# A change to a kernel

A Trainium2 kernel in raw Bass for eight cores. Each change is traced through the code before it is run; then its result is given, and at the end why.

## The inputs

The reference program's inputs, by name, type and shape, before any split over the cores:

~~~text
L0_attn_x: float32 [8, 2048, 2048]
L0_attn_w_project: float32 [6144, 2048]
L0_attn_w_out: float32 [2048, 2048]
L0_ffn_base_w: float32 [2048, 2048]
L0_ffn_base_b: float32 [2048]
L0_ffn_router_w: float32 [8, 2048]
L0_ffn_router_b: float32 [8]
L0_ffn_lora_A: float32 [8, 2048, 16]
L0_ffn_lora_B: float32 [8, 16, 2048]
L1_attn_rms_w: float32 [2048]
L1_attn_A_w: float32 [2048, 2048]
L1_attn_A_b: float32 [2048]
L1_attn_B_w: float32 [2048, 2048]
L1_attn_Ca_w: float32 [2048, 2048]
L1_attn_Cb_w: float32 [2048, 2048]
L1_attn_D_w: float32 [2048, 2048]
L1_attn_out_w: float32 [2048, 2048]
L1_attn_out_b: float32 [2048]
L1_ffn_gate_up_packed: int32 [11264, 256]
L1_ffn_gate_up_scales: float16 [16, 11264]
L1_ffn_down_packed: int32 [2048, 704]
L1_ffn_down_scales: float16 [44, 2048]
~~~

## The kernel

This version passes the check below. Parts that the changes do not touch are left out, as marked.

~~~python
import numpy as np
import ml_dtypes
import concourse.bass as bass
import concourse.mybir as mybir
from concourse.bass_utils import run_bass_kernel_spmd
F32 = mybir.dt.float32
BF16 = mybir.dt.bfloat16
F16 = mybir.dt.float16
I16 = mybir.dt.int16
U16 = mybir.dt.uint16
U32 = mybir.dt.uint32
AL = mybir.AluOpType
# ... lines 13 to 15 left out
D = 2048
T = 2048
TH = 1024
NCH = 16
NH = 16
# ... lines 21 to 23 left out
IH = 5632
GUO = 11264
NGC = 44
# ... lines 27 to 74 left out
class KB:
    def __init__(self, nc):
# ... lines 77 to 82 left out
        base = (nc.sbuf_base + 31) // 32 * 32
# ... lines 84 to 86 left out
    def sem(self, name):
        if name not in self.sems:
            g = self.nc.semaphore(name)
            h = g.__enter__()
            self._semctx.append(g)
            self.sems[name] = h
            self.cnt[name] = 0
        return self.sems[name]
    def inc(self, instr, name, k=1):
        instr.then_inc(self.sem(name), k)
        self.cnt[name] += k
        if k >= 16 and k % 16 == 0:
            self.dma_sems.add(name)
        return self.cnt[name]
    def n(self, name):
        self.sem(name)
        return self.cnt[name]
    def w(self, eng, name, val):
        if val > 0:
            eng.wait_ge(self.sem(name), val)
    def dinc(self, instr, name, idx, k=16):
        self.inc(instr, f"{name}_{idx % 2}", k)
    def dw(self, eng, name, idx, k=16):
        eng.wait_ge(self.sem(f"{name}_{idx % 2}"), k * (idx // 2 + 1))
    def dwfull(self, eng, name, total0, total1):
        self.w(eng, f"{name}_0", total0)
        self.w(eng, f"{name}_1", total1)
    def vop(self, instr, name="vch"):
        return self.inc(instr, name, 1)
    def vwait(self, eng, name="vch"):
        self.w(eng, name, self.n(name))
    def sb(self, name, shape, dt):
        nb = 1
        for s in shape[1:]:
            nb *= s
        nb *= _DTSIZE[dt]
        nb = (nb + 31) // 32 * 32
        for idx, (lo, hi) in enumerate(self.freelist):
            if hi - lo >= nb:
                self.freelist[idx] = (lo + nb, hi)
                if lo + nb == hi:
                    self.freelist.pop(idx)
                self.live[name] = (lo, lo + nb)
                used = sum(b - a for (a, b) in (v for v in self.live.values()))
                self.hwm = max(self.hwm, used)
                return self.nc.alloc_sbuf_tensor_at(name, shape, dt, offset=lo)
        raise MemoryError(f"arena OOM for {name} need {nb} free={self.freelist}")
# ... lines 134 to 145 left out
    def ps(self, name, shape, dt=F32):
        g = self.nc.psum_tensor(name, shape, dt)
# ... lines 148 to 153 stand in the diff
        self.units = [("gu", wb, sl) for wb in range(4) for sl in range(22)] + \
                     [("dn", wb, sl) for wb in range(11) for sl in range(4)]
        self.nu = len(self.units)
        self.ld_i = self.vec_i = self.st_i = 0
        self.ins = ins
        self.scr = scr
# ... lines 160 to 164 left out
    def _src(self, u):
        kind, wb, sl = u
        if kind == "gu":
            return (self.ins["gu16"][wb, :, sl * 512:(sl + 1) * 512],
                    self.ins["gusc"][wb, :, sl * 512:(sl + 1) * 512])
        return (self.ins["dn16"][wb, :, sl * 512:(sl + 1) * 512],
                self.ins["dnsc"][wb, :, sl * 512:(sl + 1) * 512])
    def pump_sync(self, eng, n, lag=2):
        kb = self.kb
        for _ in range(n):
            progressed = False
            while self.st_i < self.nu and (self.st_i <= self.ld_i - lag or self.ld_i >= self.nu):
                self._store(eng)
                progressed = True
            if self.ld_i < self.nu:
                i = self.ld_i
                kb.w(eng, "dq_v", (i - 1) * 2)
                pk_src, sc_src = self._src(self.units[i])
                kb.dinc(eng.dma_start(out=self.pk[i % 2][:], in_=pk_src), "dq_ld", i)
                kb.dinc(eng.dma_start(out=self.sc[i % 2][:], in_=sc_src), "dq_ld", i)
                self.ld_i += 1
                progressed = True
            if not progressed:
# ... lines 188 to 206 stand in the diff
        for _ in range(n):
            if self.vec_i >= self.nu:
                return
            i = self.vec_i
            kb.dw(v, "dq_ld", i, 32)
            words = self.pk[i % 2][:].bitcast(U32)
            S = self.sc[i % 2]
            for p in range(2):
                kb.w(v, "dq_v", 2 * i + p)
                for q in range(2):
                    jp = 2 * p + q
                    if jp < 3:
                        kb.vop(v.tensor_scalar(self.mag[q][:], words, 9 - 4 * jp, 0x0E000E00,
                                               AL.logical_shift_left, AL.bitwise_and))
                        kb.vop(v.tensor_scalar(self.sgn[q][:], words, 12 - 4 * jp, 0x80008000,
                                               AL.logical_shift_left, AL.bitwise_and))
                    else:
                        kb.vop(v.tensor_scalar(self.mag[q][:], words, 3, 0x0E000E00,
                                               AL.logical_shift_right, AL.bitwise_and))
                        kb.vop(v.tensor_single_scalar(self.sgn[q][:], words, 0x80008000, AL.bitwise_and))
                base = kb.n("vch") - 4
                for q in range(2):
# ... lines 229 to 235 stand in the diff
                    w = v.tensor_tensor(ob, self.mag[q][:].bitcast(F16), S[:], AL.mult)
                    if q == 0:
# ... lines 238 to 255 left out
ATT_NEXP = [1 if all(qs == 0 for (_, qs, _) in rec) else len(rec) for (_, rec) in ATT_GROUPS]
ATT_CUMEXP = np.cumsum(ATT_NEXP).tolist()
ATT_QLAST = {}
for _gi, (_qq, _) in enumerate(ATT_GROUPS):
# ... lines 260 to 267 stand in the diff
    total = 12 * 16 + 4
    first_of_block = [gi for gi in range(ATT_NG) if gi == 0 or ATT_GROUPS[gi - 1][0] != ATT_GROUPS[gi][0]]
# ... lines 270 to 272 left out
    for k, gi in enumerate(rest):
        out[gi] = left * (k + 1) // len(rest) - left * k // len(rest)
    steps = []
    for n, (kind, b) in enumerate(ITEMS):
# ... lines 277 to 282 left out
    for gi in range(ATT_NG):
# ... lines 284 to 292 left out
    for n, (kind, b) in enumerate(ROUTER):
# ... lines 294 to 306 left out
def build_program(upto=99):
    nc = bass.Bass("TRN2", target_bir_lowering=False)
    ins = {}
    ins["xT"] = nc.dram_tensor("xT", [D, T], F32, kind="ExternalInput").ap()
    ins["xtok"] = nc.dram_tensor("xtok", [T, D], F32, kind="ExternalInput").ap()
    ins["wqkv"] = nc.dram_tensor("wqkv", [NH, NCH, 128, 384], F32, kind="ExternalInput").ap()
    for nm in ["woT", "baseT", "OwT", "AwT", "BwT", "CawT", "CbwT", "DwT"]:
        ins[nm] = nc.dram_tensor(nm, [NCH, 128, NCH * 128], F32, kind="ExternalInput").ap()
    for nm, shape in [("base_b", [128, NCH]), ("A_b", [128, NCH]), ("out_b", [128, NCH]),
                      ("rms_w", [128, NCH]), ("routerT", [128, NCH * EE]),
                      ("router_b", [EE, 1]), ("aallT", [128, NCH * ER]), ("ballT", [ER, D])]:
        ins[nm] = nc.dram_tensor(nm, shape, F32, kind="ExternalInput").ap()
    ins["gu16"] = nc.dram_tensor("gu16", [4, 128, GUO], I16, kind="ExternalInput").ap()
    ins["gusc"] = nc.dram_tensor("gusc", [4, 128, GUO], F16, kind="ExternalInput").ap()
    ins["dn16"] = nc.dram_tensor("dn16", [11, 128, D], I16, kind="ExternalInput").ap()
    ins["dnsc"] = nc.dram_tensor("dnsc", [11, 128, D], F16, kind="ExternalInput").ap()
    out = nc.dram_tensor("x2T", [D, T], F32, kind="ExternalOutput").ap()
    scr = {
# ... lines 325 to 332 stand in the diff
    negtri_np = np.where(np.arange(128)[:, None] <= np.arange(128)[None, :], 0.0, -1e9).astype(BF).view(np.uint16)
    emap_np = np.zeros((EE, ER), BF)
# ... lines 335 to 340 left out
    kb = KB(nc)
    sb, free = kb.sb, kb.free
# ... lines 343 to 350 left out
    CN2K = sb("CN2K", [128, 1], F32)
    BBH = sb("BBH", [128, NCH], F32)
    OBH = sb("OBH", [128, NCH], F32)
    ABH = sb("ABH", [128, NCH], F32)
# ... lines 355 to 361 left out
    dq = DQ(kb, ins, scr)
    blockg = nc.Block()
    block = blockg.__enter__()
    @block.gpsimd
    def _(g):
        for tile, val in [(ONESF, 1.0), (ONESB, 1.0), (CEXPS, RSQ_HD),
                          (CEXPB, EXP_BIAS), (CN2K, 1.0 / D)]:
            kb.inc(g.memset(tile[:], val), "inim", 1)
        for dst, src in [(BBH[:], ins["base_b"]), (OBH[:], ins["out_b"]),
                         (ABH[:], ins["A_b"]), (RWH[:], ins["rms_w"]),
                         (RBH[:], ins["router_b"]), (BAL[:], ins["ballT"]),
                         (AAL[:], ins["aallT"]), (RTW[:], ins["routerT"])]:
            kb.inc(g.dma_start(out=dst, in_=src), "ini", 16)
        kb.inc(g.dma_start(out=IDENT[:].bitcast(U16), in_=c_ident.ap()), "ini", 16)
        kb.inc(g.dma_start(out=IDENTF[:], in_=c_identf.ap()), "ini", 16)
        kb.inc(g.dma_start(out=NEGT[:].bitcast(U16), in_=c_neg.ap()), "ini", 16)
        kb.inc(g.dma_start(out=EMAP[:].bitcast(U16), in_=c_emap.ap()), "ini", 16)
    INI = kb.n("ini")
    INIM = kb.n("inim")
    QT = [sb(f"QT{i}", [128, T], BF16) for i in range(2)]
    KT = [sb(f"KT{i}", [128, T], BF16) for i in range(2)]
    VTF = [sb(f"VTF{i}", [128, T], BF16) for i in range(2)]
    VX = [sb(f"VX{i}", [128, 512], BF16) for i in range(2)]
# ... lines 385 to 390 left out
    p_hi = kb.ps("p_hi", [128, 2048], F32)
    p_m1 = p_hi[:, 0:512]
    p_m2 = p_hi[:, 512:1024]
    p_tr = p_hi[:, 1024:1536].bitcast(BF16)
    p_st = p_hi[:, 1536:2048]
# ... lines 396 to 399 left out
    def xt_bank(tt, half):
        k = (tt % 2) * 2 + half
# ... lines 402 to 444 stand in the diff
        t.wait_ge(kb.sem("ini"), INI)
        t.wait_ge(kb.sem("inim"), INIM)
        for tt in range(NCH + 4):
            if tt < NCH:
                t.wait_ge(kb.sem("xnk"), tt + 1)
                for half in range(2):
                    kb.w(t, "xte", 2 * (tt - 2) + half + 1)
                    for j in range(8):
                        c = half * 8 + j
                        i = t.transpose(xt_bank(tt, half)[:, j * 128:(j + 1) * 128],
# ... lines 455 to 464 stand in the diff
            for half in range(2):
                s.wait_ge(kb.sem("xth"), 2 * tt + half + 1)
                kb.inc(s.activation(xn_block(tt, half),
                                    xt_bank(tt, half).rearrange("p (c t) -> p c t", t=128), AF.Copy), "xte", 1)
        for tt in range(NCH):
            s.wait_ge(kb.sem("rcv"), tt + 1)
            kb.inc(s.activation(RST[tt % 2][:, 0:1], RST[tt % 2][:, 1:2], AF.Sqrt), "rst", 1)
# ... lines 472 to 481 stand in the diff
            kb.w(sync, "xnk", tt - 2)
            kb.inc(sync.dma_start(out=XTK[tt % 3][:], in_=ins["xtok"][tt * 128:(tt + 1) * 128, :]),
                   f"xtl_{tt % 3}", 16)
        dq.pump_sync(sync, 2, lag=99)
        dq.pump_sync(sync, 4)
    @block.vector
    def _(v):
        def stats(tt):
# ... lines 490 to 497 left out
            kb.vop(v.tensor_scalar(RST[tt % 2][:, 0:1], STM[tt % 2][:, 1:2], 1e-5, None, AL.add, AL.bypass))
            kb.vwait(v)
            kb.inc(v.reciprocal(RST[tt % 2][:, 1:2], RST[tt % 2][:, 0:1]), "rcv", 1)
        def normalise(tt):
            v.wait_ge(kb.sem("rst"), tt + 1)
            kb.w(v, "xth", 2 * (tt - 1))
            kb.inc(v.tensor_scalar(XNK[tt % 2][:], XTK[tt % 3][:], STM[tt % 2][:, 0:1], RST[tt % 2][:, 0:1],
                                   AL.subtract, AL.mult), "xnk", 1)
        for tt in range(NCH):
            stats(tt)
# ... lines 508 to 514 stand in the diff
        EB = [sb(f"EB{i}", [128, 1024], BF16) for i in range(2)]
        RD = sb("RD", [128, 512], F32)
        free("QT0", "KT0", "VTF0", "VX0", "VX1", "WQH0", "WQH1")
# ... lines 518 to 528 left out
        def per_token(col):
# ... lines 530 to 536 left out
        def router_step(t, n, c):
            kind, b = ROUTER[n]
            if c <= 0:
                if n < 2:
                    t.wait_ge(kb.sem("qe"), 16 * NH)
# ... lines 542 to 583 left out
        def top2_gates(v):
# ... lines 585 to 591 left out
            kb.vop(v.scalar_tensor_tensor(LGT[:], LGT[:], -1e9, LGD[:], AL.mult, AL.add))
# ... lines 593 to 595 left out
            kb.vop(v.tensor_tensor(by_token(LGT), by_token(LGD), per_token(m2), AL.is_ge))
            kb.vwait(v)
            v.wait_ge(kb.sem("gex"), 1)
            kb.vop(v.tensor_tensor(LGT[:], LGT[:], EL8[:], AL.mult))
# ... lines 600 to 603 left out
            kb.vwait(v)
            kb.inc(v.tensor_tensor(by_token(G2D), by_token(LGT), per_token(inv), AL.mult), "gts", 1)
        @block.gpsimd
# ... lines 607 to 613 stand in the diff
                    kb.dinc(g.dma_start(out=dst, in_=src), "wq", h, 16)
        @block.tensor
        def _(t):
# ... lines 617 to 623 stand in the diff
                def s_group(gi):
                    qq, rec = ATT_GROUPS[gi]
                    if gi >= 2:
                        t.wait_ge(kb.sem("exf"), base_exp + ATT_CUMEXP[gi - 2])
                    elif h > 0:
                        t.wait_ge(kb.sem("exf"), base_exp)
                    half = (gi % 2) * 1024
                    for kti, (kt, qs, dg) in enumerate(rec):
                        lo = half + kti * 512 + qs
                        i = t.matmul(p_big[:, lo: half + (kti + 1) * 512],
                                     KT[h % 2][:, kt * 128:(kt + 1) * 128],
                                     QT[h % 2][:, qq * 512 + qs:(qq + 1) * 512],
                                     start=True, stop=(dg is None))
                        if dg is not None:
                            i = t.matmul(p_big[:, lo:lo + 128], IDENT[:], NEGT[:], start=False, stop=True)
                    kb.inc(i, "sgr", 1)
                def do_group(gi):
# ... lines 641 to 647 stand in the diff
                    for kti, (kt, qs, dg) in enumerate(rec):
                        st = first and kti == 0
# ... lines 650 to 653 left out
                        i = t.matmul(p_m1[:, qs:512], VTF[h % 2][:, kt * 128:(kt + 1) * 128],
                                     EB[gi % 2][:, kti * 512 + qs:(kti + 1) * 512],
                                     start=st, stop=last)
                    kb.inc(i, "oco", 1)
                for gi in range(ATT_NG):
# ... lines 659 to 668 stand in the diff
            for n, c in RFILL[ATT_NG]:
                router_step(t, n, c)
        @block.scalar
        def _(s):
            s.wait_ge(kb.sem("ini"), INI)
            s.wait_ge(kb.sem("inim"), INIM)
            for h in range(NH):
                base_exp = h * ATT_TOTEXP
                base_grp = h * ATT_NG
                for gi, (qq, rec) in enumerate(ATT_GROUPS):
# ... lines 679 to 686 left out
                    else:
                        for kti, (kt, qs, dg) in enumerate(rec):
                            i = s.activation(EB[gi % 2][:, kti * 512 + qs:(kti + 1) * 512],
# ... lines 690 to 700 stand in the diff
        def _(v):
            for h in range(NH):
# ... lines 703 to 705 left out
                for gi in range(ATT_NG + 1):
                    if gi in BLOCK_END:
# ... lines 708 to 712 left out
                        i = v.scalar_tensor_tensor(OA[:, h * T + qq * 512:h * T + (qq + 1) * 512],
                                                   p_m1, 1.0, RD[:], AL.mult, AL.mult)
# ... lines 715 to 723 left out
        def _(sync):
            dq.pump_sync(sync, 58)
    if upto >= 2:
# ... lines 727 to 747 left out
        def _(g):
            for oc in range(NCH):
                if oc < 2:
                    g.wait_ge(kb.sem("qp"), 16 * NH)
                else:
                    kb.w(g, "ept", 2 * (oc - 1))
                kb.inc(g.dma_start(out=WPA[oc % 2][:], in_=ins["baseT"][oc]), f"wp2_{oc % 2}", 16)
                kb.inc(g.dma_start(out=WPB[oc % 2][:], in_=ins["woT"][oc]), f"wp2_{oc % 2}", 16)
        @block.tensor
        def _(t):
            t.wait_ge(kb.sem("exf"), NH * ATT_TOTEXP)
            for oc in range(NCH):
                kb.dw(t, "wp2", oc, 32)
                for th in range(2):
# ... lines 762 to 771 left out
                    if oc == 0:
                        t.wait_ge(kb.sem("oan"), 4 * (NH - 1) + 2 * th + 2)
# ... lines 774 to 791 left out
        def _(sync):
            for hc in range(32):
                if hc < 2:
                    sync.wait_ge(kb.sem("oco"), NH * ATT_NG)
                    sync.wait_ge(kb.sem("oan"), 4 * NH)
                    sync.wait_ge(kb.sem("rev"), len(ROUTER))
                else:
                    kb.w(sync, "epv", hc - 1)
                kb.dinc(sync.dma_start(out=XB[hc % 2][:], in_=xsrc(hc)), "xl2", hc)
                if hc % 4 != 2:
                    dq.pump_sync(sync, 1)
# ... lines 803 to 807 left out
        def _(s):
            def mean(th):
                s.wait_ge(kb.sem("c3t"), 2 * th + 1)
                s.wait_ge(kb.sem("epv"), 31 + th)
                kb.inc(s.activation(MU[th][:], sum_banks(th, 0), AF.Identity, scale=CN2K[:, 0:1]), "c3s", 1)
            for hc in range(32):
                if hc == 31:
                    mean(0)
                    s.wait_ge(kb.sem("c3v"), 1)
                    kb.inc(s.activation(S1A[0][:], S1A[0][:], AF.Sqrt), "c3s", 1)
                s.wait_ge(kb.sem("epv"), hc + 1)
                kb.w(s, "f3", 2 * hc)
                kb.inc(s.activation(SQT[:], X1B[hc % 2][:], AF.Square), "sq3", 1)
                kb.dinc(s.dma_start(out=x1src(hc), in_=X1B[hc % 2][:]), "x1s", hc)
            mean(1)
            s.wait_ge(kb.sem("c3v"), 2)
            kb.inc(s.activation(S1A[1][:], S1A[1][:], AF.Sqrt), "c3s", 1)
# ... lines 825 to 836 left out
        def _(v):
# ... lines 838 to 861 left out
    if upto >= 3:
# ... lines 863 to 866 left out
        AA = sb("AA", [128, T], F32)
        UU = sb("UU", [128, T], F32)
        YT = [sb(f"YT{c}", [128, T], BF16) for c in range(8)]
# ... lines 870 to 882 left out
        def _(v):
            v.wait_ge(kb.sem("ept"), 32)
            for k in range(NCH):
                z_step(v, k)
            variance(v, 1)
        @block.sync
        def _(sync):
            sync.wait_ge(kb.sem("ept"), 32)
            sync.wait_ge(kb.sem("epv"), 32)
            sync.wait_ge(kb.sem("f3"), 64)
            kb.dwfull(sync, "x1s", 256, 256)
            for k in range(32):
                kb.w(sync, "p3z", k - NXL + 1)
                kb.inc(sync.dma_start(out=X1R[k % NXL][:], in_=x1src(2 * (k % NCH) + k // NCH)),
                       f"xl3_{k % NXL}", 16)
            dq.pump_sync(sync, 24)
    if upto >= 4:
        free("TRZ0", "TRZ1", "S1A0", "S1A1", *[f"X1R{i}" for i in range(3, NXL)])
        YT += [sb(f"YT{c}", [128, T], BF16) for c in range(8, NCH)]
        WKEYS = ["CawT", "CbwT", "AwT", "DwT", "BwT"]
# ... lines 903 to 921 left out
        def _(g):
            g.wait_ge(kb.sem("ept"), 32)
            g.wait_ge(kb.sem("epv"), 32)
            g.wait_ge(kb.sem("f3"), 64)
            kb.dwfull(g, "x1s", 256, 256)
            for r in range(6 * NCH):
                src = ins[WKEYS[r % 5]][r // 5] if r < 5 * NCH else ins["OwT"][r - 5 * NCH]
                if r >= NRING:
                    p = r - NRING
                    g.wait_ge(kb.sem("p4t"), (FIDX[(p // 5, p % 5, 1)] if p < 5 * NCH else 2 * p + 1) + 1)
                kb.inc(g.dma_start(out=WR[r % NRING][:], in_=src), f"wr_{r % NRING}", 16)
        @block.tensor
        def _(t):
            for f, (nn, w, th) in enumerate(FILLS):
                r = 5 * nn + w
                t.wait_ge(kb.sem(f"wr_{r % NRING}"), 16 * (r // NRING + 1))
                wait_slot(t, f)
                dst = fill_slot(f)
                for c in range(NCH):
                    if nn == 0 and w == 0:
                        t.wait_ge(kb.sem("p3z"), NCH * th + c + 1)
                    for s2 in range(2):
                        i = t.matmul(dst[:, s2 * 512:(s2 + 1) * 512],
                                     WR[r % NRING][:, c * 128:(c + 1) * 128],
                                     Z[:, c * T + th * TH + s2 * 512:c * T + th * TH + (s2 + 1) * 512],
                                     start=(c == 0), stop=(c == NCH - 1))
                kb.inc(i, "p4t", 1)
        @block.scalar
        def _(s):
            for nn, w, th in FILLS:
# ... lines 952 to 955 left out
                dst, func, kw = YT[nn], AF.Silu, {}
                if w == 2:
                    dst, func, kw = AA, AF.Sigmoid, {"bias": ABH[:, nn:nn + 1]}
                    kb.w(s, "scn", 2 * (nn - 1) + th + 1)
                elif w == 3:
                    dst, func = UU, AF.Sigmoid
# ... lines 962 to 964 left out
                if (nn, w, th) == (2, 3, 1):
                    for q in range(4):
                        part = S2A[q // 2][:, (q % 2) * 512:(q % 2 + 1) * 512]
# ... lines 968 to 970 left out
        def _(v):
# ... lines 972 to 977 left out
            def scan(nn, th):
                fl, sl = (nn, 4, th), hs(th)
# ... lines 980 to 993 left out
            def recip_rstd(v, th):
                kb.vop(v.tensor_scalar(S2A[th][:], S2A[th][:], 1e-5, None, AL.add, AL.bypass))
                kb.vwait(v)
                for q in range(2):
                    part = S2A[th][:, q * 512:(q + 1) * 512]
# ... lines 999 to 1007 left out
            for nn in range(1, NCH):
                gate(nn, 0)
                gate(nn, 1)
                dq.vec(v, 2)
# ... lines 1012 to 1015 left out
                dq.vec(v, 1)
        @block.sync
# ... lines 1018 to 1024 stand in the diff
             "dq_mag0", "dq_mag1", "dq_sgn0", "dq_sgn1")
        WG6 = [sb("WG60", [128, NCH * 256], BF16)]
        WGU6 = [sb("WGU60", [128, NCH * 256], BF16)]
        TR5 = sb("TR5", [128, TH], F32)
# ... lines 1029 to 1040 stand in the diff
            sync.wait_ge(kb.sem("dq_v"), 2 * dq.nu)
            sync.wait_ge(kb.sem("dq_st_0"), DQST)
            sync.wait_ge(kb.sem("dq_st_1"), DQST)
            load_gu(sync, 0)
        @block.tensor
        def _(t):
            for oc in range(NCH):
                r = 5 * NCH + oc
                t.wait_ge(kb.sem(f"wr_{r % NRING}"), 16 * (r // NRING + 1))
                for th in range(2):
                    f = 2 * r + th
                    wait_slot(t, f)
                    dst = fill_slot(f)
                    for c in range(NCH):
                        if oc == 0:
                            t.wait_ge(kb.sem("p4y"), 2 * c + th + 1)
                        for s2 in range(2):
                            i = t.matmul(dst[:, s2 * 512:(s2 + 1) * 512],
                                         WR[r % NRING][:, c * 128:(c + 1) * 128],
                                         YT[c][:, th * TH + s2 * 512:th * TH + (s2 + 1) * 512],
                                         start=(c == 0), stop=(c == NCH - 1))
                    kb.inc(i, "p4t", 1)
        @block.scalar
        def _(s):
            for hc in range(3):
                s.wait_ge(kb.sem("p3z"), 32)
                kb.inc(s.dma_start(out=X1R[hc][:], in_=x1src(hc)), f"xl5_{hc}", 16)
            for hc in range(32):
                c, th = hc // 2, hc % 2
                s.wait_ge(kb.sem("p5v"), hc + 1)
                kb.dinc(s.dma_start(out=scr["p1"].ap()[c * 128:(c + 1) * 128, th * TH:(th + 1) * TH],
                                    in_=P1S[hc % 2][:]), "p1st", hc)
                if hc + 3 < 32:
                    kb.inc(s.dma_start(out=X1R[hc % 3][:], in_=x1src(hc + 3)), f"xl5_{hc % 3}", 16)
        @block.vector
        def _(v):
# ... lines 1077 to 1086 left out
            v.wait_ge(kb.sem("dq_st_0"), DQST)
            v.wait_ge(kb.sem("dq_st_1"), DQST)
            norm(0)
            for hc in range(32):
# ... lines 1091 to 1097 left out
                kb.vop(v.scalar_tensor_tensor(P1S[hc % 2][:], fill_slot(NFILL + hc), OBH[:, oc:oc + 1],
                                              XN0[:, oc * T + th * TH:oc * T + (th + 1) * TH], AL.add, AL.add))
                kb.vwait(v)
                kb.inc(v.tensor_add(P1S[hc % 2][:], P1S[hc % 2][:], X1R[hc % 3][:]), "p5v", 1)
    if upto >= 6:
        free("P1S0", "P1S1", "TR5", "XB0", "XB1", "S2A0", "S2A1", "X1R0", "X1R1", "X1R2",
             *[f"YT{c}" for c in range(NCH)], *[f"WR{i}" for i in range(NRING)])
        WG6.append(sb("WG61", [128, NCH * 256], BF16))
        WGU6.append(sb("WGU61", [128, NCH * 256], BF16))
        XN1R = XN0
        HQ = sb("HQ", [128, NGC * 512], BF16)
        WD6 = [sb(f"WD6{i}", [128, 11 * 512], BF16) for i in range(2)]
        SG6 = [sb(f"SG6{i}", [128, 512], BF16) for i in range(2)]
        YF = sb("YF", [128, NCH * 512], BF16)
        SQ6 = sb("SQ6", [128, 512], F32)
        S2F = sb("S2F", [128, 512], F32)
# ... lines 1114 to 1119 stand in the diff
            sync.wait_ge(kb.sem("p4t"), 2 * 6 * NCH)
            for tq in range(4):
                for g2 in range(22):
                    li = tq * 22 + g2
                    if tq > 0 and 4 <= g2 <= 19:
                        sdc = g2 - 4
                        sli = (tq - 1) * 16 + sdc
                        sync.wait_ge(kb.sem("p6x2"), sli + 1)
                        kb.dinc(sync.dma_start(out=out[sdc * 128:(sdc + 1) * 128, (tq - 1) * 512:tq * 512],
                                               in_=X2B[sdc % 2][:]), "outs", sli)
                    if li >= 1:
                        kb.w(sync, "hqv", (li - 1) * 2)
                        load_gu(sync, li)
# ... lines 1133 to 1143 stand in the diff
            return BANKS[(tq + 1) % 2][og % 2]
        def up_bank(tq, og):
            return BANKS[(tq + 1) % 2][2 + og % 2]
        def down_bank(tq, dg, dc4):
            return BANKS[(tq + dg) % 2][dc4]
        def sum_bank(tq):
            return BANKS[(tq + 1) % 2][0]
        @block.tensor
        def _(t):
            t.wait_ge(kb.sem("p5n"), 32)
            t.wait_ge(kb.sem("p5v"), 2 * NCH - 2)
            for tq in range(4):
# ... lines 1156 to 1162 stand in the diff
                        kb.w(t, "hqv", gi6 - 1)
                        if tq > 0 and og == 0:
                            t.wait_ge(kb.sem("p6sq"), 16 * (tq - 1) + 12)
                        for c in range(NCH):
                            i = t.matmul(gate_bank(tq, og),
                                         WG6[li % 2][:, c * 256 + j * 128:c * 256 + (j + 1) * 128],
                                         XN1R[:, c * T + tb:c * T + tb + 512],
                                         start=(c == 0), stop=(c == NCH - 1))
                        kb.inc(i, "p6g", 1)
                        for c in range(NCH):
                            i = t.matmul(up_bank(tq, og),
                                         WGU6[li % 2][:, c * 256 + j * 128:c * 256 + (j + 1) * 128],
                                         XN1R[:, c * T + tb:c * T + tb + 512],
                                         start=(c == 0), stop=(c == NCH - 1))
                        kb.inc(i, "p6u", 1)
                        if tq > 0 and og == 1:
                            t.wait_ge(kb.sem("p6sf"), 16 * tq)
# ... lines 1180 to 1185 stand in the diff
                        if kq == 0:
                            t.wait_ge(kb.sem("hqv"), 44 * (tq + 1))
                            if di == 0:
                                t.wait_ge(kb.sem("p5v"), 2 * NCH)
                            if dg == 0:
                                kb.w(t, "p6v2", tq)
                            else:
                                kb.w(t, "p6sq", tq * 16 + (dg - 1) * 4)
                        for ch in range(11):
                            for dc4 in range(4):
                                i = t.matmul(down_bank(tq, dg, dc4),
                                             WD6[di % 2][:, ch * 512 + dc4 * 128:ch * 512 + dc4 * 128 + 128],
                                             HQ[:, (kq * 11 + ch) * 512:(kq * 11 + ch + 1) * 512],
                                             start=(kq == 0 and ch == 0), stop=(kq == 3 and ch == 10))
                        kb.inc(i, "p6dk", 1)
# ... lines 1201 to 1203 left out
        def _(s):
# ... lines 1205 to 1207 left out
            for tq in range(4):
                for og in range(44):
                    gi6 = tq * 44 + og
                    if tq > 0 and og % 2 == 0 and 8 <= og <= 38:
                        pli = (tq - 1) * 16 + (og - 4) // 2
                        pdc, ptq = pli % 16, pli // 16
                        kb.w(s, "p6x2", pli - 1)
                        kb.dinc(s.dma_start(out=P1B[pdc % 2][:],
                                            in_=scr["p1"].ap()[pdc * 128:(pdc + 1) * 128,
                                                               ptq * 512:(ptq + 1) * 512]),
                                "p1l6", pli)
                    if tq > 0 and og == 4:
                        s.wait_ge(kb.sem("p6v2"), tq)
                        kb.w(s, "p6x2", 16 * (tq - 1))
                        kb.inc(s.activation(GF[:], S2F[:], AF.Sqrt), "p6s2", 1)
# ... lines 1223 to 1233 stand in the diff
                        kb.inc(i, "p6ys", 1)
                        kb.w(s, "p6sf", fli)
                        i = s.activation(SQ6[:], down_bank(tq, dgi, dc4), AF.Square, scale=WSC)
                        kb.inc(i, "p6sq", 1)
# ... lines 1238 to 1249 stand in the diff
                dc, ltq = li % 16, li // 16
                kb.dw(v, "p1l6", li)
                if li >= 2:
                    kb.dw(v, "outs", li - 2)
                v.wait_ge(kb.sem("p6s2"), ltq + 1)
                kb.vwait(v)
                kb.vop(v.scalar_tensor_tensor(X2B[dc % 2][:], YF[:, dc * 512:(dc + 1) * 512], 1.0,
                                              GF[:], AL.mult, AL.mult))
                kb.vwait(v)
                i = v.tensor_add(X2B[dc % 2][:], X2B[dc % 2][:], P1B[dc % 2][:])
                kb.inc(i, "p6x2", 1)
            def rms(tq):
                v.wait_ge(kb.sem("p6st"), tq + 1)
                kb.vwait(v)
                kb.vop(v.tensor_scalar(S2F[:], sum_bank(tq), 1.0 / D, 1e-6, AL.mult, AL.add))
                kb.vwait(v)
                kb.inc(v.reciprocal(S2F[:], S2F[:]), "p6v2", 1)
            for tq in range(4):
                for og in range(44):
                    gi6 = tq * 44 + og
                    if og == 0 and tq > 0:
                        v.wait_ge(kb.sem("p6dk"), 16 * tq)
                    v.wait_ge(kb.sem("p6gs"), gi6 + 1)
                    v.wait_ge(kb.sem("p6u"), gi6 + 1)
                    i = v.scalar_tensor_tensor(HQ[:, og * 512:(og + 1) * 512],
                                               up_bank(tq, og), WSC, SG6[og % 2][:], AL.mult, AL.mult)
# ... lines 1276 to 1278 left out
                    if tq > 0 and og % 2 == 1 and 5 <= og < 37:
                        x2_chunk((tq - 1) * 16 + (og - 5) // 2)
                for fi16 in range(16):
                    v.wait_ge(kb.sem("p6sq"), tq * 16 + fi16 + 1)
                    if fi16 == 0:
                        kb.w(v, "p6s2", tq)
                        i = v.tensor_copy(S2F[:], SQ6[:])
                    else:
# ... lines 1287 to 1302 stand in the diff
            sync.wait_ge(kb.sem(nm), kb.cnt[nm])
    blockg.__exit__(None, None, None)
# ... lines 1305 to 1328 left out
~~~

## The check

Each version is built for the chip and then run in the instruction-level simulator with its race detector on. The run must end, and the outputs must be finite and agree with the reference within bounds. A version can fail by a data race, a semaphore race, a deadlock, NaN or inf, wrong values, a read of memory that it has not written, or a refusal by the build. The simulator fills memory that was never written with NaN and refuses most reads of bytes that still belong to an earlier tile.

## Change 1, to the kernel above

~~~diff
--- before.py
+++ after.py
@@ -148,6 +148,8 @@
         t = g.__enter__()
         self.guards[name] = g
         return t
+GROW = NCH * 256
+DROW = 11 * 512
 class DQ:
     def __init__(self, kb, ins, scr):
         self.kb = kb
@@ -188,19 +190,26 @@
                 break
         while lag < 99 and self.st_i < self.ld_i - 1:
             self._store(eng)
+    @staticmethod
+    def stored(i):
+        return 16 * i + 16 * min(i, 88)
     def _store(self, eng):
         kb = self.kb
         i = self.st_i
         kind, wb, sl = self.units[i]
         scrt = self.scr["wgu"] if kind == "gu" else self.scr["wdn"]
-        ncols = GUO if kind == "gu" else D
-        R = 4 if kind == "gu" else 11
         for p in range(2):
-            off = wb * 128 * ncols + sl * 512 + 2 * p * R * 128 * ncols
-            dst = bass.AP(scrt, off, [[ncols, 128], [R * 128 * ncols, 2], [1, 512]])
+            src = self.out[p][:].rearrange("p (j o) -> p j o", j=2)
+            if kind == "gu":
+                dsts = [(bass.AP(scrt, (2 * sl + k) * 128 * GROW + (2 * p * 4 + wb) * 256,
+                                 [[GROW, 128], [4 * 256, 2], [1, 256]]),
+                         src[:, :, k * 256:(k + 1) * 256]) for k in range(2)]
+            else:
+                dsts = [(bass.AP(scrt, (sl * 4 + 2 * p) * 128 * DROW + wb * 512,
+                                 [[DROW, 128], [128 * DROW, 2], [1, 512]]), src)]
             eng.wait_ge(kb.sem("dq_v"), 2 * i + p + 1)
-            kb.inc(eng.dma_start(out=dst, in_=self.out[p][:].rearrange("p (j o) -> p j o", j=2)),
-                   f"dq_st_{p}", 16)
+            for dst, part in dsts:
+                kb.inc(eng.dma_start(out=dst, in_=part), f"dq_st_{p}", 16)
         self.st_i += 1
     def vec(self, v, n):
         kb = self.kb
@@ -229,7 +238,7 @@
                     kb.w(v, "vch", base + 2 * q + 2)
                     kb.vop(v.tensor_tensor(self.mag[q][:], self.mag[q][:], self.sgn[q][:], AL.bitwise_or))
                 if i > 0:
-                    v.wait_ge(kb.sem(f"dq_st_{p}"), 16 * i)
+                    v.wait_ge(kb.sem(f"dq_st_{p}"), self.stored(i))
                 for q in range(2):
                     kb.w(v, "vch", base + 5 + q)
                     ob = self.out[p][:, q * 512:(q + 1) * 512]
@@ -260,8 +269,9 @@
     ATT_QLAST[_qq] = _gi
 ATT_TOTEXP = ATT_CUMEXP[-1]
 BLOCK_END = {gi + 1: qq for qq, gi in ATT_QLAST.items()}
-DQ_ATT = [(1, 1, 2, 0)] * 15 + [(0, 0, 0, 0)]
-ITEMS_FIRST = [(k, b) for b in range(4) for k in "QKVT"]
+DQ_ATT = [(0, 1, 1, 0)] + [(1, 1, 2, 0)] * 14 + [(0, 0, 0, 0)]
+EARLY = [(hh, k, b) for b in range(4)
+         for hh, k in [(0, "Q"), (0, "V"), (0, "K"), (0, "T"), (1, "V"), (1, "Q"), (1, "K"), (1, "T")]]
 ITEMS = [("Q", 0), ("Q", 1), ("Q", 2), ("Q", 3), ("K", 0), ("K", 1), ("K", 2), ("K", 3),
          ("V", 0), ("V", 1), ("T", 0), ("V", 2), ("T", 1), ("V", 3), ("T", 2), ("T", 3)]
 def _fill():
@@ -325,8 +335,8 @@
         "x1": nc.dram_tensor("s_x1", [D, T], F32, kind="Internal"),
         "xn1": nc.dram_tensor("s_xn1", [D, T], BF16, kind="Internal"),
         "p1": nc.dram_tensor("s_p1", [D, T], F32, kind="Internal"),
-        "wgu": nc.dram_tensor("s_wgu", [D, GUO], BF16, kind="Internal"),
-        "wdn": nc.dram_tensor("s_wdn", [IH, D], BF16, kind="Internal"),
+        "wgu": nc.dram_tensor("s_wgu", [44, 128, GROW], BF16, kind="Internal"),
+        "wdn": nc.dram_tensor("s_wdn", [16, 128, DROW], BF16, kind="Internal"),
     }
     ident_np = np.eye(128, dtype=BF).view(np.uint16)
     identf_np = np.eye(128, dtype=np.float32)
@@ -402,43 +412,46 @@
         return p_xt[:, k * 1024:(k + 1) * 1024]
     def xn_block(tt, half):
         return XN0[:].rearrange("p (c t) -> p c t", t=T)[:, half * 8:(half + 1) * 8, tt * 128:(tt + 1) * 128]
-    def item_of(hh, n):
-        return (ITEMS if hh else ITEMS_FIRST)[n]
-    def item_f32(hh, n):
-        return p_st[:, 0:512] if n % 2 == 0 else p_hi[:, 1024:1536]
-    def item_bf16(hh, n):
-        return p_st[:, 0:256].bitcast(BF16) if n % 2 == 0 else p_tr[:, 0:512]
-    def item_step(t, hh, n, c):
-        kind, b = item_of(hh, n)
-        m = hh * 16 + n
+    def item(m):
+        return EARLY[m] if m < 32 else (m // 16, *ITEMS[m % 16])
+    def item_f32(m):
+        return p_st[:, 0:512] if m % 2 == 0 else p_hi[:, 1024:1536]
+    def item_bf16(m):
+        return p_st[:, 0:256].bitcast(BF16) if m % 2 == 0 else p_tr[:, 0:512]
+    def last_use_of_weights(hh):
+        return max(m for m in range(16 * max(hh, 0) if hh > 1 else 0, 16 * hh + 16 if hh > 1 else 32)
+                   if item(m)[0] == hh and item(m)[1] != "T") + 1
+    def item_step(t, m, c):
+        hh, kind, b = item(m)
         if c <= 0:
-            if n == 0:
+            if kind != "T":
                 kb.dw(t, "wq", hh, 32)
             kb.w(t, "qe", m - 1)
         if kind == "T":
-            nv = (ITEMS if hh else ITEMS_FIRST).index(("V", b))
-            t.wait_ge(kb.sem("qe"), hh * 16 + nv + 1)
+            base = 0 if m < 32 else 16 * hh
+            nv = next(k for k in range(base, m) if item(k) == (hh, "V", b))
+            t.wait_ge(kb.sem("qe"), nv + 1)
             for j in range(4):
-                i = t.transpose(item_bf16(hh, n)[:, j * 128:(j + 1) * 128],
+                i = t.transpose(item_bf16(m)[:, j * 128:(j + 1) * 128],
                                 VX[b % 2][:, j * 128:(j + 1) * 128], IDENT[:])
             kb.inc(i, "qp", 1)
         else:
             pi = "QKV".index(kind)
-            i = t.matmul(item_f32(hh, n),
+            i = t.matmul(item_f32(m),
                          WQH[hh % 2][:, c * 384 + pi * 128:c * 384 + pi * 128 + 128],
                          XN0[:, c * T + b * 512:c * T + (b + 1) * 512],
                          start=(c == 0), stop=(c == NCH - 1))
             if c == NCH - 1:
                 kb.inc(i, "qp", 1)
-    def item_evac(s, hh, n):
-        kind, b = item_of(hh, n)
-        s.wait_ge(kb.sem("qp"), hh * 16 + n + 1)
+    def item_evac(s, m):
+        hh, kind, b = item(m)
+        s.wait_ge(kb.sem("qp"), m + 1)
         if kind == "V":
-            dst, src = VX[b % 2][:], item_f32(hh, n)
+            dst, src = VX[b % 2][:], item_f32(m)
         elif kind == "T":
-            dst, src = VTF[hh % 2][:, b * 512:(b + 1) * 512], item_bf16(hh, n)
+            dst, src = VTF[hh % 2][:, b * 512:(b + 1) * 512], item_bf16(m)
         else:
-            dst, src = (QT if kind == "Q" else KT)[hh % 2][:, b * 512:(b + 1) * 512], item_f32(hh, n)
+            dst, src = (QT if kind == "Q" else KT)[hh % 2][:, b * 512:(b + 1) * 512], item_f32(m)
         kb.inc(s.activation(dst, src, AF.Copy), "qe", 1)
     @block.tensor
     def _(t):
@@ -455,10 +468,10 @@
                                         XNK[tt % 2][:, c * 128:(c + 1) * 128], IDENT[:])
                     kb.inc(i, "xth", 1)
             if tt >= 4:
-                n = tt - 4
-                t.wait_ge(kb.sem("xte"), 8 * (n // 4 + 1))
-                for c in range(NCH) if n % 4 < 3 else [-1]:
-                    item_step(t, 0, n, c)
+                for m in (2 * tt - 8, 2 * tt - 7):
+                    t.wait_ge(kb.sem("xte"), 8 * (m // 8 + 1))
+                    for c in range(NCH) if item(m)[1] != "T" else [-1]:
+                        item_step(t, m, c)
     @block.scalar
     def _(s):
         def evac(tt):
@@ -472,10 +485,11 @@
             if tt > 0:
                 evac(tt - 1)
                 if tt >= 5:
-                    item_evac(s, 0, tt - 5)
+                    item_evac(s, 2 * tt - 10)
+                    item_evac(s, 2 * tt - 9)
         evac(NCH - 1)
-        for n in range(NCH - 5, 16):
-            item_evac(s, 0, n)
+        for m in range(2 * NCH - 10, 32):
+            item_evac(s, m)
     @block.sync
     def _(sync):
         for tt in range(NCH):
@@ -508,7 +522,7 @@
             if tt > 0:
                 normalise(tt - 1)
         normalise(NCH - 1)
-        dq.vec(v, 4)
+        dq.vec(v, 6)
     free(*[f"XTK{i}" for i in range(3)], *[f"{n}{i}" for n in ("XNK", "STB", "STM", "RST") for i in range(2)])
     if upto >= 1:
         OA = sb("OA", [128, NH * T], BF16)
@@ -607,7 +621,7 @@
         def _(g):
             for h in range(NH):
                 if h >= 2:
-                    g.wait_ge(kb.sem("qp"), 16 * (h - 2) + 15)
+                    g.wait_ge(kb.sem("qp"), last_use_of_weights(h - 2))
                 for half in range(2):
                     src = ins["wqkv"][h, half * 8:(half + 1) * 8, :, :].transpose([1, 0, 2])
                     dst = WQH[h % 2][:].rearrange("p (c o) -> p c o", o=384)[:, half * 8:(half + 1) * 8]
@@ -617,7 +631,7 @@
             t.wait_ge(kb.sem("ini"), INI)
             t.wait_ge(kb.sem("inim"), INIM)
             for h in range(NH):
-                t.wait_ge(kb.sem("qe"), 16 * h + (8 if h else 16))
+                t.wait_ge(kb.sem("qe"), 32 if h < 2 else 16 * h + 8)
                 base_exp = h * ATT_TOTEXP
                 base_grp = h * ATT_NG
                 base_oan = h * 4
@@ -641,7 +655,7 @@
                     qq, rec = ATT_GROUPS[gi]
                     t.wait_ge(kb.sem("exf"), base_exp + ATT_CUMEXP[gi])
                     if gi == 0:
-                        t.wait_ge(kb.sem("qe"), 16 * (h + 1))
+                        t.wait_ge(kb.sem("qe"), max(32, 16 * (h + 1)))
                     first = (gi == 0 or ATT_GROUPS[gi - 1][0] != qq)
                     if first:
                         kb.w(t, "oan", base_oan + qq)
@@ -659,10 +673,10 @@
                     s_group(gi)
                     if gi >= 1:
                         do_group(gi - 1)
-                    if h + 1 < NH:
+                    if 1 <= h < NH - 1:
                         for n, c in FILL[gi]:
-                            item_step(t, h + 1, n, c)
-                    else:
+                            item_step(t, 16 * (h + 1) + n, c)
+                    elif h == NH - 1:
                         for n, c in RFILL[gi]:
                             router_step(t, n, c)
                 do_group(ATT_NG - 1)
@@ -690,11 +704,11 @@
                                              p_big[:, half + kti * 512 + qs:half + (kti + 1) * 512],
                                              AF.Exp, bias=CEXPB[:, 0:1], scale=CEXPS[:, 0:1])
                             kb.inc(i, "exf", 1)
-                    if h + 1 < NH:
+                    if 1 <= h < NH - 1:
                         for n, c in FILL[gi]:
                             if c in (-1, NCH - 1):
-                                item_evac(s, h + 1, n)
-                    elif gi == 7:
+                                item_evac(s, 16 * (h + 1) + n)
+                    elif h == NH - 1 and gi == 7:
                         s.wait_ge(kb.sem("gsh"), 1)
                         kb.inc(s.activation(EL8[:], EL8[:], AF.Exp), "gex", 1)
         @block.vector
@@ -1018,7 +1032,7 @@
         def _(sync):
             dq.pump_sync(sync, 30)
     if upto >= 5:
-        DQST = dq.nu * 16
+        DQST = dq.stored(dq.nu)
         assert dq.st_i == dq.vec_i == dq.ld_i == dq.nu
         free("AA", "UU",
              "dq_pk0", "dq_pk1", "dq_sc0", "dq_sc1", "dq_out0", "dq_out1",
@@ -1029,12 +1043,8 @@
         P1S = [sb(f"P1S{i}", [128, TH], F32) for i in range(2)]
         def load_gu(eng, li):
             g2 = li % 22
-            for dst, col in [(WG6, g2 * 256), (WGU6, IH + g2 * 256)]:
-                for hf in range(2):
-                    kb.inc(eng.dma_start(
-                        out=dst[li % 2][:].rearrange("p (c o) -> p c o", o=256)[:, hf * 8:(hf + 1) * 8],
-                        in_=scr["wgu"].ap().rearrange("(c p) o -> p c o", p=128)[
-                            :, hf * 8:(hf + 1) * 8, col:col + 256]), f"wg6_{li % 2}", 16)
+            for dst, tile in [(WG6, g2), (WGU6, 22 + g2)]:
+                kb.inc(eng.dma_start(out=dst[li % 2][:], in_=scr["wgu"].ap()[tile]), f"wg6_{li % 2}", 16)
         @block.sync
         def _(sync):
             sync.wait_ge(kb.sem("p4y"), 2 * NCH)
@@ -1114,6 +1124,13 @@
         GF = sb("GF", [128, 512], F32)
         P1B = [sb(f"P1B{i}", [128, 512], F32) for i in range(2)]
         X2B = [sb(f"X2B{i}", [128, 512], F32) for i in range(2)]
+        XN1F = XN1R[:].bitcast(F32)
+        P1L = [XN1F[:, dc * 512:(dc + 1) * 512] for dc in range(NCH)]
+        WDX = [XN1R[:, 16384 + k * 5632:16384 + (k + 1) * 5632] for k in range(2)]
+        X2L = [buf[:].bitcast(F32)[:, k * 512:(k + 1) * 512] for buf in (*WG6, *WGU6) for k in range(4)]
+        DONE = sb("DONE", [128, 1], F32)
+        def down_tile(di):
+            return WDX[di - 62] if di >= 62 else WD6[di % 2][:]
         @block.sync
         def _(sync):
             kb.dwfull(sync, "p1st", 256, 256)
@@ -1133,11 +1150,12 @@
                 for dg in range(4):
                     for kq in range(4):
                         di = tq * 16 + dg * 4 + kq
-                        kb.w(sync, "p6dk", di - 1)
-                        kb.inc(sync.dma_start(
-                            out=WD6[di % 2][:].rearrange("p (c o) -> p c o", o=512),
-                            in_=scr["wdn"].ap().rearrange("(c p) o -> p c o", p=128)[
-                                :, kq * 11:(kq + 1) * 11, dg * 512:(dg + 1) * 512]), f"wd6_{di % 2}", 16)
+                        if di >= 62:
+                            sync.wait_ge(kb.sem("p6u"), 4 * NGC)
+                        else:
+                            kb.w(sync, "p6dk", di - 1)
+                        kb.inc(sync.dma_start(out=down_tile(di), in_=scr["wdn"].ap()[dg * 4 + kq]),
+                               f"wd6_{di % 2}" if di < 62 else f"wdx_{di % 2}", 16)
         BANKS = [[p_hi[:, k * 512:(k + 1) * 512] for k in range(4)],
                  [p_big[:, k * 512:(k + 1) * 512] for k in range(4)]]
         def gate_bank(tq, og):
@@ -1156,7 +1174,7 @@
                 tb = tq * 512
                 for g2 in range(22):
                     li = tq * 22 + g2
-                    kb.dw(t, "wg6", li, 64)
+                    kb.dw(t, "wg6", li, 32)
                     for j in range(2):
                         gi6 = li * 2 + j
                         og = g2 * 2 + j
@@ -1180,6 +1198,22 @@
                             kb.inc(t.matmul(sum_bank(tq - 1), ONESF[:], S2F[:], start=True, stop=True),
                                    "p6st", 1)
                 for dg in range(4):
+                    if tq == 3 and dg == 3:
+                        t.wait_ge(kb.sem("p6sq"), tq * 16 + 8)
+                        for dc4 in range(4):
+                            for kq in range(4):
+                                di = 60 + kq
+                                if dc4 == 0 and kq < 2:
+                                    kb.dw(t, "wd6", di, 16)
+                                elif dc4 == 0:
+                                    t.wait_ge(kb.sem(f"wdx_{di % 2}"), 16)
+                                for ch in range(11):
+                                    i = t.matmul(down_bank(tq, dg, dc4),
+                                                 down_tile(di)[:, ch * 512 + dc4 * 128:ch * 512 + dc4 * 128 + 128],
+                                                 HQ[:, (kq * 11 + ch) * 512:(kq * 11 + ch + 1) * 512],
+                                                 start=(kq == 0 and ch == 0), stop=(kq == 3 and ch == 10))
+                            kb.inc(i, "p6dk", 1)
+                        continue
                     for kq in range(4):
                         di = tq * 16 + dg * 4 + kq
                         kb.dw(t, "wd6", di, 16)
@@ -1223,11 +1257,20 @@
                     s.wait_ge(kb.sem("p6g"), gi6 + 1)
                     kb.w(s, "hqv", gi6 - 1)
                     kb.inc(s.activation(SG6[og % 2][:], gate_bank(tq, og), AF.Silu, scale=WSC), "p6gs", 1)
+                if tq == 3:
+                    s.wait_ge(kb.sem("p6u"), 4 * NGC)
+                    for dc in range(NCH):
+                        kb.inc(s.dma_start(out=P1L[dc], in_=scr["p1"].ap()[dc * 128:(dc + 1) * 128, 3 * 512:4 * 512]),
+                               "p1ll", 16)
+                    s.activation(DONE[:], CN2K[:], AF.Sqrt)
                 for dgi in range(4):
-                    s.wait_ge(kb.sem("p6dk"), tq * 16 + (dgi + 1) * 4)
+                    if tq < 3 or dgi < 3:
+                        s.wait_ge(kb.sem("p6dk"), tq * 16 + (dgi + 1) * 4)
                     if dgi == 0:
                         kb.w(s, "p6x2", 16 * tq)
                     for dc4 in range(4):
+                        if tq == 3 and dgi == 3:
+                            s.wait_ge(kb.sem("p6dk"), 60 + dc4 + 1)
                         fli = tq * 16 + dgi * 4 + dc4
                         i = s.activation(YF[:, (dgi * 4 + dc4) * 512:(dgi * 4 + dc4 + 1) * 512],
                                          down_bank(tq, dgi, dc4), AF.Copy, scale=WSC)
@@ -1238,12 +1281,12 @@
             s.wait_ge(kb.sem("p6v2"), 4)
             kb.w(s, "p6x2", 48)
             kb.inc(s.activation(GF[:], S2F[:], AF.Sqrt), "p6s2", 1)
-            for li in range(3 * 16 + 2, 64):
-                dc = li % 16
-                kb.w(s, "p6x2", li - 1)
-                kb.dinc(s.dma_start(out=P1B[dc % 2][:],
-                                    in_=scr["p1"].ap()[dc * 128:(dc + 1) * 128, 3 * 512:4 * 512]),
-                        "p1l6", li)
+        X2_POOL = [2, 5, 8, 11, 14]
+        X2_DVE = [dc for dc in range(NCH) if dc not in X2_POOL]
+        def last_chunk(eng, dc, name):
+            kb.inc(eng.tensor_tensor(X2L[dc], YF[:, dc * 512:(dc + 1) * 512], GF[:], AL.mult), name, 1)
+            eng.wait_ge(kb.sem(name), kb.n(name))
+            kb.inc(eng.tensor_tensor(X2L[dc], X2L[dc], P1L[dc], AL.add), name, 1)
         @block.vector
         def _(v):
             def x2_chunk(li):
@@ -1287,16 +1330,26 @@
                         i = v.tensor_add(S2F[:], S2F[:], SQ6[:])
                     kb.inc(i, "p6sf", 1)
             rms(3)
-            for li in range(3 * 16, 64):
-                x2_chunk(li)
+            v.wait_ge(kb.sem("p1ll"), 16 * NCH)
+            v.wait_ge(kb.sem("p6u"), 4 * NGC)
+            v.wait_ge(kb.sem("p6s2"), 4)
+            for dc in X2_DVE:
+                last_chunk(v, dc, "x2v")
+        @block.gpsimd
+        def _(g):
+            g.wait_ge(kb.sem("p1ll"), 16 * NCH)
+            g.wait_ge(kb.sem("p6ys"), 64)
+            g.wait_ge(kb.sem("p6s2"), 4)
+            for dc in X2_POOL:
+                last_chunk(g, dc, "x2g")
         @block.sync
         def _(sync):
             for dc in range(NCH):
-                li = 3 * 16 + dc
-                sync.wait_ge(kb.sem("p6x2"), li + 1)
-                kb.dinc(sync.dma_start(out=out[dc * 128:(dc + 1) * 128, 3 * 512:4 * 512],
-                                       in_=X2B[dc % 2][:]), "outs", li)
-            kb.dwfull(sync, "outs", 16 * 32, 16 * 32)
+                name, order = ("x2g", X2_POOL) if dc in X2_POOL else ("x2v", X2_DVE)
+                sync.wait_ge(kb.sem(name), 2 * order.index(dc) + 2)
+                kb.inc(sync.dma_start(out=out[dc * 128:(dc + 1) * 128, 3 * 512:4 * 512], in_=X2L[dc]), "outl", 16)
+            sync.wait_ge(kb.sem("outl"), 16 * NCH)
+            kb.dwfull(sync, "outs", 16 * 24, 16 * 24)
     @block.sync
     def _(sync):
         for nm in sorted(kb.dma_sems):
~~~

### Trace

1. Hunks in order.
- `GROW = 4096`, `DROW = 5632`.
- `stored(i)` and `_store`: two DMAs per half for a "gu" unit, tiled DRAM layout, `dq_st_p` counts. `vec` waits on `stored(i)`.
- `DQ_ATT`, `EARLY`: dequantisation split; heads 0 and 1 both projected in the first phase.
- `wgu` is [44,128,4096], `wdn` is [16,128,5632].
- `item*` are indexed by m; the tensor and scalar loops do two items per tt; `vec(v, 6)`.
- The `wq` reload wait, `qe` waits in attention, and FILL only for 1 <= h < 15.
- `DQST`, and `load_gu` with two DMAs (`wg6` 32).
- Last phase: `P1L`, `WDX`, `X2L` aliases, `DONE`, `wdx_*`, reordered tq=3/dg=3, `p1ll`, `x2v`, `x2g`, `outl`.

2. Does the store address match the load? For "gu", block jp=2p+j holds row chunk jp*4+wb. The offset is `(2 * sl + k) * 128 * GROW + (2 * p * 4 + wb) * 256`, with j stepping 4*256. That is column tile 2sl+k, chunk slot (2p+j)*4+wb. Last unit: wb=3, sl=21, k=1, p=1, j=1 gives tile 43, slot 15, columns 3840..4095. `load_gu` reads tiles g2 and 22+g2; IH/256 = 22, so the up half starts at tile 22. For "dn", the tile is sl*4+2p+j and the slot wb*512; the load takes `[dg * 4 + kq]`, slot ch. With sl=dg and jp=kq these agree.

3. Counts of `dq_st_p`: unit i adds 32 below 88, then 16. `stored(88)` = 2816 and `stored(132)` = 3520; both match the increments. Could a store of unit i feed the wait for stored(i)? It waits `dq_v` >= 2i+p+1, an increment that `vec` makes only after that wait. So the wait is met only by all earlier stores in full.

4. `vec(v, 6)`: do six loads and five stores exist without help from later code? Two loads come first. The pump of 4 then does store 0/load 2, store 1/load 3, store 2/load 4, store 3/load 5, and the trailing loop `self.st_i < self.ld_i - 1` does store 4. Unit 5 needs stored(5), units 0..4. Total of `vec` work through attention: 6+2+56 = 64, as before (4+60). `pump_sync(58)` resumes at load 6, waiting `dq_v` >= 10.

5. Early items. At tt=4 the tensor queue does m=0,1, waiting `xte` >= 8, supplied by `evac(3)`, which scalar issues at tt=4. At tt=5 scalar does `evac(4)` and then item evacs 0 and 1, whose `qp` is 2 after tensor tt=4. Tensor tt=5 runs m=2 (`qe` >= 1) and m=3, a T needing `qe` >= 2; both are available. At tt=8, m=8 needs `xte` 16 from `evac(7)`, whose transposes come from tensor tt=7. At tt=15 scalar evacuates 20 and 21, made at tensor tt=14. The tail is 22..31 against tensor tt=15..19. No cycle appears.

6. Is VX overwritten early? In a block the order is V0 (m=1), T0 (m=3), V1 (m=4), T1 (m=7), all using `VX[b % 2]`. The evacuation of V1 waits for `qp` >= 5, and the Trainium skill's TensorE page says matmuls complete in program order, so T0 has read VX by then. PSUM parity m%2 is protected by `kb.w(t, "qe", m - 1)`, which means evacs 0..m-2 are done.

7. Weights reload. `last_use_of_weights(0)`: last non-T of head 0 is m=26, giving 27. Head 1: m=30, giving 31. Head 2: ITEMS index 13 is V3, giving 46. Could a `wq` wait meet a later load's increments? The wait is made only for `kind != "T"`, so the last one precedes the `qp` value that releases the reload of the same parity. That closes it.

8. Attention. Heads 0 and 1 wait for `qe` 32; head 2 waits 40 (eight Q/K items), then 48 at gi=0. Head 1 issues m=32..47, and scalar evacuates with the same `1 <= h < NH - 1`. Head 2 writes QT[0] in head 1; its evac follows a matmul queued behind all head 0 matmuls. The router branch stays at h=15.

9. `load_gu`: each li now adds 32 to `wg6_{li%2}`, and the tensor wait is `kb.dw(t, "wg6", li, 32)`. These agree.

10. Down tiles at tq=3, dg=3. Loads 60 and 61 wait `p6dk` 59 and 60, both reached from di 0..59. Loads 62 and 63 wait for `p6u` 176, already met. The tensor waits `wd6_0` and `wd6_1` at 16*31, matching 31 loads of each parity, then `wdx_0`, `wdx_1` at 16. Sync never waits for `p6dk` above 60, so the new dc4-outer order, which counts 61..64, cannot block it. PSUM: `down_bank(3, 3, dc4)` is BANKS[0][dc4], last evacuated in dg=1 at `p6sq` 56, which is the wait written.

11. Scalar there: dgi=3 waits `60 + dc4 + 1`, so bank dc4 is finished. While it is read the tensor writes bank dc4+1, a different 2 KiB bank, so no collision. Vector's accumulation still counts `p6sq` to 64.

12. Aliases in XN1R: 32768 bf16 per partition. P1L takes bf16 elements 0..16383; WDX takes 16384..27647. They are disjoint and in range. Who else reads XN1R? Gate and up matmuls end at `p6u` 176, which both scalar and sync await. Vector's phase 5 reads: the tensor started after `p5v` 30, covering hc<=29, elements below 30720; chunk 15 lies outside the aliases. Scalar has itself waited for `p5v` 32.

13. Is DRAM `p1` complete when P1L loads? Sync waits `dwfull(sync, "p1st", 256, 256)` before loading later gate tiles, which lead through `wg6` and tensor to `p6u`. Ordered. P1L's readers wait `p1ll` 256, the total of 16 loads.

14. X2L over WG6/WGU6: four buffers of 2048 fp32, four chunks each, 16 in all. Vector waits `p6u` 176; gpsimd waits `p6ys` 64, which scalar increments after its own `p6u` wait. So the weights are no longer read. GF: `p6s2` reaches 4 with the final Sqrt. YF for vector: `p6sq` 64 and `p6s2` 4 follow the YF copies on scalar's strict FIFO.

15. Are the gpsimd operands legal? YF, GF, P1L and X2L are all SBUF; the skill's GPSIMD page forbids only PSUM and describes `tensor_tensor` add there, in fp32. Its cross-core warning does not bite: each instruction reads the partitions it wrote, and `eng.wait_ge(kb.sem(name), kb.n(name))` separates the pair. Sync waits 2*index+2, the add's count.

16. Removed waits: `x2_chunk` now ends at li=47, so `p6x2` ends at 48; the largest wait is 48 (P1B load 49, and final scalar). `outs` has 48 stores, 24 per parity, matching `16 * 24`. P1B loads 48 and 49 still happen unread, but wait on `p6x2` 47 and 48, so harmless.

17. `DONE` adds 32 bytes; the large phase-6 tiles shown come to 198656 bytes, but the constants' sizes are partly left out, so the total cannot be formed. DONE is written by scalar from CN2K and never read. Its semaphore is absent, and nothing depends on it.

18. Weighing: no fault was found. The riskiest new access is the DMA writes of P1L and WDX into XN1R while the kernel still runs; they are closed by `wait_ge(kb.sem("p6u"), 4 * NGC)` on both issuing queues. Remaining doubt lies in left-out lines that use `DQ_ATT` and in arena space. The forecast is a pass.

Verdict before the run: it passes the check (chance of passing: 88 in 100).

### Result

The version passed the check. It also gave the right result on a Trainium2 chip.

## Why change 1 passed

A near version failed with a semaphore race:

~~~text
SemaphoreRace: SP (I-26212) increments semaphore 172:wd6_0 from 496 to 512 and is not ordered after PE (I-34852)'s wait for it >= 496, which can be met by SP (I-26208) (incremented it to 496) and also by this update: on hardware the wait may pass after either.
~~~

From that version to this one:

~~~diff
--- before.py
+++ after.py
@@ -1156,5 +1156,5 @@
                             kb.w(sync, "p6dk", di - 1)
                         kb.inc(sync.dma_start(out=down_tile(di), in_=scr["wdn"].ap()[dg * 4 + kq]),
-                               f"wd6_{di % 2}", 16)
+                               f"wd6_{di % 2}" if di < 62 else f"wdx_{di % 2}", 16)
         BANKS = [[p_hi[:, k * 512:(k + 1) * 512] for k in range(4)],
                  [p_big[:, k * 512:(k + 1) * 512] for k in range(4)]]
@@ -1204,6 +1204,8 @@
                             for kq in range(4):
                                 di = 60 + kq
-                                if dc4 == 0:
+                                if dc4 == 0 and kq < 2:
                                     kb.dw(t, "wd6", di, 16)
+                                elif dc4 == 0:
+                                    t.wait_ge(kb.sem(f"wdx_{di % 2}"), 16)
                                 for ch in range(11):
                                     i = t.matmul(down_bank(tq, dg, dc4),
~~~

The near version broke at the semaphore of the last two down-projection loads. Loads 62 and 63 go to `WDX`, separate memory, so their own wait is only `sync.wait_ge(kb.sem("p6u"), 4 * NGC)`; the last `p6dk` wait ahead of them on the queue is load 61's, for 60, which the end of tile 59 meets. Nothing then orders them after the tensor queue's waits for loads 60 and 61, or after the increments that those waits count.

The near version put them on `wd6_{di % 2}`. Load 60 is the 31st on `wd6_0`, so the tensor wait is for 16*31 = 496. Load 62 raises the same semaphore from 496 to 512. The message names that pair: SP (I-26212) is not ordered after PE (I-34852)'s wait for >= 496, which SP (I-26208) can meet and which I-26212's own update can meet too. The Trainium skill's DMA page gives the rule: two DMAs in flight on one semaphore can let a wait pass before the earlier one has landed.

Here `f"wd6_{di % 2}" if di < 62 else f"wdx_{di % 2}"` gives loads 62 and 63 one semaphore each, and `t.wait_ge(kb.sem(f"wdx_{di % 2}"), 16)` takes the full count. Earlier loads stay ordered because `kb.w(sync, "p6dk", di - 1)` holds load di until tile di-2 has been consumed, after the tensor's wait.

The trace in hindsight. Step 10 decided it: it counted `wd6_0` and `wd6_1` at 16*31 and `wdx_0`, `wdx_1` at 16. It did not say why separate names are needed, and step 18 named the memory aliases, not this semaphore, as the riskiest access.

Step 17 rested partly on left-out lines, as did the `DQ_ATT` doubt. The pass settles arena space and the `DQ_ATT` split for this build, and the chip run gave the right result.

To carry over. When a change lets a late DMA start without waiting for the consumer of an earlier one or for that one's own completion, check that it does not raise the semaphore on which that earlier DMA is awaited, unless the wait takes the total of both; otherwise give the late one its own.
